# A change to a kernel

A Trainium2 kernel in raw Bass for eight cores. Each change is traced through the code before it is run; then its result is given, and at the end why.

## The inputs

From the reference program:

~~~python
kernel_name = 'mk_conv_seq_d2_conv_nhwc256_r4_4aea4e'
~~~

The reference program's inputs, by name, type and shape, before any split over the cores:

~~~text
x: float32 [32, 56, 56, 64]
L0_conv_kernel: float32 [3, 3, 64]
L1_conv_afno_w1: float32 [2, 16, 4, 32]
L1_conv_afno_b1: float32 [2, 16, 32]
L1_conv_afno_w2: float32 [2, 16, 32, 4]
L1_conv_afno_b2: float32 [2, 16, 4]
L1_conv_wq: float32 [64, 64]
L1_conv_bq: float32 [64]
L1_conv_wk: float32 [64, 64]
L1_conv_bk: float32 [64]
L1_conv_wv: float32 [64, 64]
L1_conv_bv: float32 [64]
L1_conv_lnk_g: float32 [8, 8]
L1_conv_lnk_b: float32 [8, 8]
L1_conv_lnv_g: float32 [8, 8]
L1_conv_lnv_b: float32 [8, 8]
L1_conv_wo: float32 [64, 64]
L1_conv_bo: float32 [64]
L1_conv_w_up: float32 [512, 64]
L1_conv_b_up: float32 [512]
L1_conv_w_down: float32 [64, 512]
L1_conv_b_down: float32 [64]
L1_conv_n1_g: float32 [64]
L1_conv_n1_b: float32 [64]
L1_conv_n2_g: float32 [64]
L1_conv_n2_b: float32 [64]
L1_conv_n3_g: float32 [64]
L1_conv_n3_b: float32 [64]
~~~

## The kernel

This version passes the check below. Parts that the changes do not touch are left out, as marked.

~~~python
from contextlib import ExitStack
import numpy as np
import concourse.bass as bass
import concourse.mybir as mybir
F32 = mybir.dt.float32
F32R = mybir.dt.float32r
ALU = mybir.AluOpType
ACT = mybir.ActivationFunctionType
AX_X = mybir.AxisListType.X
B, H, W, C = 32, 56, 56, 64
CORES = 8
BC = B // CORES
PAIRS = BC // 2
TOK = H * W
KW = W // 2 + 1
FREQ = KW * H
NB, EXP, HEADS = 16, 8, 8
BS, DH = C // NB, C // HEADS
HID = BS * EXP
RELU_DVE = [(5, 6, 7)] + [(0, 3, 6)] * 7
FF = C * EXP
EPS, LAM = 1e-5, 0.01
P = 128
BANK = 512
T2 = 2 * W
NT = H // 2
CH = 8 * W
NCH = TOK // CH
QUARTERS = [(0, 7), (7, 7), (14, 7), (21, 8)]
KW_JOBS = [j for k, n in QUARTERS for j in ((k, 4), (k + 4, n - 4))]
assert sum(n for _, n in QUARTERS) == KW
STEPS = [(0, 0), (0, 1), (1, 0), (2, 0), (3, 0), (1, 1), (2, 1), (3, 1)]
MOVES = [(0, 1, 1, 4), (0, 2, 3, 8), (1, 1, 3, 8)]
HC = 2 * NB * HID // P
ST_BANKS = [(len(STEPS) * HC + g) % 6 for g in range(6)] + [6, 7]
UC = FF // P
# ... lines 37 to 46 stand in the diff
STORES = ((0, 3), (3, 2), (5, 1), (6, 1))
VALUES_DVE = tuple(range(0, KV_JOBS, 3)) + (KV_JOBS - 1,)
NEXT_TAPS = (1, 2, 2, 2, 1, 0, 0)
ZW = KW * 2
DW = 2 * ZW
KP = (KW + 1) // 2
TAPS = [(dy, dx) for dy in range(3) for dx in range(3) if (dy, dx) != (1, 1)]
# ... lines 54 to 90 left out
def laid_out(w):
# ... lines 92 to 106 left out
    for n in range(NB):
        c, blk, half = n // 2, n % 2, n // (NB // 2)
        rows = slice(n * BS - half * (C // 2), (n + 1) * BS - half * (C // 2))
# ... lines 110 to 128 left out
    w_up, w_down = np.asarray(w["L1_conv_w_up"]), np.asarray(w["L1_conv_w_down"])
    out["w_up"] = np.tile(w_up.T, (2, 1))
# ... lines 131 to 153 left out
def build(nc, x, out, groups, places):
    ctx = ExitStack()
    with ctx:
        def sb(name, shape, dt=F32):
            return ctx.enter_context(nc.sbuf_tensor(name, shape, dt))
        stored = ctx.enter_context(nc.semaphore("stored"))
        sems = []
        def sem(name):
            s = ctx.enter_context(nc.semaphore(name))
            sems.append(s)
            return s
        big = sb("big", [P, 2 * 2 * UC * CH])
        used = groups["prep"].shape[1]
        group_sb = {"first": sb("first_w", list(groups["first"].shape)), "kept": sb("kept_w", list(groups["kept"].shape)),
                    "prep": big[:, 0:used]}
# ... lines 169 to 177 stand in the diff
        wo_v, wq_g, gc = sb("wo_v", [P, P]), sb("wq_g", [P, P]), sb("gc", [P, P])
        cb0, qb = sb("cb0", [P, 1]), sb("qb", [P, 1])
        y_b = sb("y_b", [P, 1])
        kvb_col = sb("kvb_col", [P, 2])
        up_b = sb("up_b", [P, UC])
        clip_lo, clip_hi = sb("clip_lo", [P, 1]), sb("clip_hi", [P, 1])
        dc_b, dc_s = sb("dc_b", [P, 1]), sb("dc_s", [P, 1])
        xin = sb("xin", [P, TOK])
        x1 = sb("x1", [P, TOK])
        flat = sb("flat", [P, H * ZW])
        zw = flat[:, :].rearrange("p (k h r) -> p k h r", h=H, r=2)
        x3 = flat[:, 0:TOK]
        tk = sb("tk", [P, 2 * KP * P])
        tk_tile = tk[:, :].rearrange("p (t c) -> p t c", c=P)
        tk_part = tk[:, :].rearrange("p (k r c) -> p k r c", k=KP, c=P)
        parts = sb("parts", [P, 4 * FREQ])
        f_hi, f_lo = (parts[:, n * 2 * FREQ:(n + 1) * 2 * FREQ].bitcast(F32R) for n in range(2))
        ostage = sb("ostage", [P, TOK])
# ... lines 196 to 202 stand in the diff
        kc = big[:, 0, 0:7, :].rearrange("p a b -> p (a b)")[:, 0:6 * BANK].rearrange(
            "p (n c) -> p n c", c=BANK)
        kv_sq = big[:, 1, 0:5, :].rearrange("p a b -> p (a b)")[:, 0:4 * BANK].rearrange(
            "p (n c) -> p n c", c=BANK)
        vhat = sb("vhat", [P, 3, 2, P])
        khat = sb("khat", [P, 3, 2, P + 2])
        sx = sb("sx", [P, 2 * FREQ])
        spec = sx[:, :].rearrange("p (b f) -> p b f", b=2)
        vw = sx[:, :].rearrange("p (h k r) -> p h k r", h=H, r=2)
        sq = sb("sq", [P, 2, BANK])
        clip = sq
        ln_sum, ln_std, ln_rstd = (sb("ln_" + n, [P, NT * 2]) for n in ("sum", "std", "rstd"))
        kv_sum, kv_std = (sb("kv_" + n, [P, 2, BANK // DH]) for n in ("sum", "std"))
# ... lines 216 to 221 left out
        ps = ctx.enter_context(nc.psum_tensor("ps", [P, 8, BANK], F32))
        first_in, top_in, low_in, prep_in, kept_in = (
            sem(n) for n in ("first_in", "top_in", "low_in", "prep_in", "kept_in"))
        diag_out, conv_mm, conv_act, tap_out, conv_pool = (
            sem(n) for n in ("diag_out", "conv_mm", "conv_act", "tap_out", "conv_pool"))
        eps_set, w_mm, w_act, w_sel, w_sign, w_fold_mm = (
            sem(n) for n in ("eps_set", "w_mm", "w_act", "w_sel", "w_sign", "w_fold_mm"))
        ones_out = sem("ones_out")
        x_in, conv_done = sem("x_in"), sem("conv_done")
        ln1_mm, ln1_out, ln1_sq, ln1_sum, ln1_std, ln1_rstd, x_norm = (
            sem(n) for n in ("ln1_mm", "ln1_out", "ln1_sq", "ln1_sum", "ln1_std", "ln1_rstd", "x_norm"))
        dw_mm, dw_out, dc_in, zw_ready, zt_mm, zt_act, zt_dve, dh_mm, fh_out, fl_out = (
            sem(n) for n in ("dw_mm", "dw_out", "dc_in", "zw_ready", "zt_mm", "zt_act", "zt_dve", "dh_mm", "fh_out", "fl_out"))
        v_dve, v_pool = sem("v_dve"), sem("v_pool")
        fh_moved, fl_moved = ([sem(f"{n}_moved{b}") for b in range(2)] for n in ("fh", "fl"))
        m_in = [sem(f"m_in{n}") for n in range(len(MOVES))]
        l1_mm, relu_act, relu_dve, l2_mm, clip_out, spec_out = (
            sem(n) for n in ("l1_mm", "relu_act", "relu_dve", "l2_mm", "clip_out", "spec_out"))
        st_mm, st_act, st_dve, ih_mm, v_out, vt_mm, vt_act, vt_dve, iw_mm, x2_out = (
            sem(n) for n in ("st_mm", "st_act", "st_dve", "ih_mm", "v_out", "vt_mm", "vt_act", "vt_dve", "iw_mm", "x2_out"))
        ln2_mm, ln2_sq, ln2_sum, ln2_std, ln2_rstd, ln2_out, x3_mm, x3_out = (
            sem(n) for n in ("ln2_mm", "ln2_sq", "ln2_sum", "ln2_std", "ln2_rstd", "ln2_out", "x3_mm", "x3_out"))
        kv_mm, kc_out, kv_sqd, kv_summed, kv_stdd, kv_rstdd, k_hat, kv_acc = (
            sem(n) for n in ("kv_mm", "kc_out", "kv_sqd", "kv_summed", "kv_stdd", "kv_rstdd", "k_hat", "kv_acc"))
        kvt_ready, kv_chain, t1_mm, t1_out, mix_mm, mix_ready = (
# ... lines 247 to 254 stand in the diff
            return ps[0:parts, b, 0:n]
        def quarter(n):
            k, m = QUARTERS[n]
            return slice(k * H, (k + m) * H)
        def st_pairs(g):
            return range(2 * g, min(2 * g + 2, KP))
        def moved(b, half, part, ri, f, cols):
            row, ch = part * 64 + ri * 32, b * C + half * 32
            return (f_mov[row:row + 32, 2 * b + half, cols],
                    f[ch:ch + 32, ri * FREQ + cols.start:ri * FREQ + cols.stop])
        def wait_values(eng, t):
            on_dve = sum(job <= t for job in VALUES_DVE)
            if t in VALUES_DVE:
                eng.wait_ge(v_dve, on_dve)
            else:
                eng.wait_ge(v_pool, t + 1 - on_dve)
# ... lines 271 to 279 left out
        def st_copy(k):
            rows, o = min(T2, FREQ - k * T2), (k % 2) * 2 * P
            dst = tk_part[0:rows, k, :, :].rearrange("p r (g c) -> p g r c", c=16)
            src = ps[0:rows, ST_BANKS[k // 2], o:o + 2 * P].rearrange("p (g r c) -> p g r c", r=2, c=16)
            return dst, src
        def wait_relu(eng, job):
            step, c = divmod(job, HC)
            on_dve = sum(len(chunks) for chunks in RELU_DVE[:step]) + sum(d <= c for d in RELU_DVE[step])
            if c in RELU_DVE[step]:
# ... lines 289 to 294 stand in the diff
            else:
                eng.wait_ge(odd, job // 2 + 1)
        def tap_area(t, row, n):
            dy, dx = TAPS[t]
            r0, r1 = max(row, 1 - dy), min(row + n, H + 1 - dy)
            c0, c1 = max(0, 1 - dx), min(W, W + 1 - dx)
            rows = xin[:, :].rearrange("p (h w) -> p h w", w=W)
            return (r0, r1, c0, c1), rows[:, r0 + dy - 1:r1 + dy - 1, c0 + dx - 1:c1 + dx - 1]
        def taps_from(row):
            all_pixels = TAPS.index((0, 1) if row else (2, 1))
            return [all_pixels] + [t for t in range(len(TAPS)) if t != all_pixels]
# ... lines 306 to 316 left out
        def conv_tap(dve, i, row, n):
            to, before, src = tap_regions(i, row, n)
            dve.scalar_tensor_tensor(to, src, tap_weight(i, row), before, ALU.mult, ALU.add).then_inc(conv_done, 1)
# ... lines 320 to 322 left out
        def deviations(act, first, last, done):
            at = slice(first * 8, last * 8)
            act.activation(ln_std[0:T2, at], ln_sum[0:T2, at], ACT.Sqrt, bias=eps[0:T2, :]).then_inc(done, 1)
# ... lines 326 to 328 left out
        def ln1_product(pe, g):
            if g == 0:
                pe.wait_ge(conv_done, len(TAPS))
            if g < 2:
                pe.wait_ge(o_out, LN1_FROM - 1)
            if g == NEXT_DVE:
                pe.wait_ge(conv_pool, len(TAPS))
            if g >= 2:
                pe.wait_ge(ln1_out, g - 1)
            for s in range(4):
                t = 4 * g + s
                mm = pe.matmul(ps[0:T2, NEXT_BANKS[g % 2], s * P:(s + 1) * P], x1[:, t * T2:(t + 1) * T2],
                               wt["k_centre"][:, :], start=True, stop=True)
            mm.then_inc(ln1_mm, 1)
# ... lines 343 to 348 left out
        def ln1_squares_sum(dve, g):
            dve.wait_ge(ln1_sq, g + 1)
            dve.tensor_copy(tk[0:T2, g * BANK:(g + 1) * BANK], bank(NEXT_BANKS[g % 2], BANK, T2)).then_inc(ln1_out, 1)
            squares_sum(dve, g, sq[0:T2, g % 2, :], ln1_sum)
        def ln1_norm(dve, g):
            tiles = tk[0:T2, g * BANK:(g + 1) * BANK].rearrange("p (n c) -> p n c", c=C)
            dve.wait_ge(ln1_out, g + 1)
            dve.tensor_tensor(tiles, tiles, ln_rstd[0:T2, g * 8:(g + 1) * 8].unsqueeze(2).broadcast_to([T2, 8, C]),
                              ALU.mult).then_inc(x_norm, 1)
        DW_BANKS = (2, 3, 4, 7, 5)
        def row_transform(pe, g):
# ... lines 360 to 362 left out
            for s in range(4):
                mm = pe.matmul(ps[:, DW_BANKS[g % 5], s * DW:(s + 1) * DW], tk_tile[0:T2, 4 * g + s, :],
                               wt["k_dft_w"][:, :], start=True, stop=True)
            mm.then_inc(dw_mm, 1)
        def row_transform_copy(act, g):
            act.wait_ge(dw_mm, g + 1)
            act.activation(zw[:, :, 8 * g:8 * g + 8, :].rearrange("p k h r -> p h k r"),
                           bank(DW_BANKS[g % 5], 4 * DW).rearrange("p (h k r) -> p h k r", h=8, r=2), ACT.Copy,
                           scale=col["n1_g"]).then_inc(dw_out, 1)
# ... lines 372 to 379 left out
        def wait_conv(eng, blk):
            for done, pieces, each in ((conv_act, PE_ROWS, 1), (conv_done, DVE_ROWS, len(TAPS)), (conv_pool, POOL_ROWS, len(TAPS))):
                last = [i for i, (row, n) in enumerate(pieces) if row < 8 * blk + 8 and row + n > 8 * blk]
                if last:
                    eng.wait_ge(done, each * (last[-1] + 1))
        def product_place(job):
            return parts[:, (job % PRODUCTS) * CH:(job % PRODUCTS + 1) * CH]
        with nc.Block() as block:
# ... lines 388 to 396 left out
            def _(pool):
# ... lines 398 to 401 left out
                pool.tensor_tensor(y_b[:, :], col["b_down"], col["n3_b"], ALU.add)
                pool.tensor_scalar(dc_b[:, :], col["n1_b"], float(np.sqrt(W)), None, ALU.mult)
                pool.tensor_scalar(dc_s[:, :], col["n1_b"], float(np.sqrt(TOK)), None, ALU.mult)
                for i, (row, n) in enumerate(POOL_ROWS):
                    for t in range(len(TAPS)):
                        job = i * len(TAPS) + t
                        pool.wait_ge(tap_out, job + 1)
                        if t:
# ... lines 410 to 418 stand in the diff
                for n in ("r_lnk_g", "r_lnk_b"):
                    pool.tensor_tensor(wt[n][:, :], wt[n][:, :], wt["k_head_mask"][:, :], ALU.mult)
            @block.tensor
            def _(pe):
                def conv_rows(i):
                    row, n = PE_ROWS[i]
                    pe.wait_ge(top_in, 16)
                    o = bank(CONV_BANKS[i], n * W).rearrange("p (h w) -> p h w", w=W)
                    pe.matmul(o, eye[:, :], xin[:, row * W:(row + n) * W].rearrange("p (h w) -> p h w", w=W),
                              start=True, stop=False)
                    for t in range(len(TAPS)):
                        (r0, r1, c0, c1), src = tap_area(t, row, n)
                        mm = pe.matmul(o[:, r0 - row:r1 - row, c0:c1], diag[:, t * P:(t + 1) * P], src,
                                       start=False, stop=(t == len(TAPS) - 1))
                    mm.then_inc(conv_mm, 1)
                def centre(i):
# ... lines 435 to 437 left out
                    for s in range(4):
                        t = 4 * LN1_ORDER[i] + s
                        mm = pe.matmul(ps[0:T2, LN1_BANKS[i % 4], s * P:(s + 1) * P], x1[:, t * T2:(t + 1) * T2],
                                       wt["k_centre"][:, :], start=True, stop=True)
                    mm.then_inc(ln1_mm, 1)
                def rows_dft(i):
# ... lines 444 to 446 left out
                    for s in range(4):
                        mm = pe.matmul(ps[:, ROW_BANKS[i % 2], s * DW:(s + 1) * DW], tk_tile[0:T2, 4 * LN1_ORDER[i] + s, :],
                                       wt["k_dft_w"][:, :], start=True, stop=True)
                    mm.then_inc(dw_mm, 1)
                def weight_products():
# ... lines 452 to 457 left out
                    for u in range(UC):
                        mm = pe.matmul(ps[:, 2, 3 * P + 3 + u:3 * P + 4 + u], wt["w_up"][:, u * P:(u + 1) * P],
                                       wt["w_n3_b0"][:, :], start=True, stop=True)
                    mm.then_inc(w_mm, 1)
# ... lines 462 to 472 left out
                pe.wait_ge(diag_out, len(TAPS))
# ... lines 474 to 491 left out
            def _(act):
# ... lines 493 to 498 left out
                def tap_products(i, taps):
                    row, n = POOL_ROWS[i]
                    for t in taps:
# ... lines 502 to 505 left out
                        act.activation(tap_product(t, row, n, product_place(job)), src, ACT.Copy,
                                       scale=tap_weight(t, row)).then_inc(tap_out, 1)
                def conv_copy(i):
                    row, n = PE_ROWS[i]
                    act.wait_ge(conv_mm, i + 1)
                    act.activation(x1[:, row * W:(row + n) * W], bank(CONV_BANKS[i], n * W), ACT.Copy).then_inc(conv_act, 1)
# ... lines 512 to 520 left out
                def spectrum_copy(i):
                    act.wait_ge(dw_mm, i + 1)
                    h = 8 * LN1_ORDER[i]
                    act.activation(zw[:, :, h:h + 8, :].rearrange("p k h r -> p h k r"),
                                   bank(ROW_BANKS[i % 2], 4 * DW).rearrange("p (h k r) -> p h k r", h=8, r=2), ACT.Copy,
                                   scale=col["n1_g"]).then_inc(dw_out, 1)
                def weight_sign(part):
                    q = (32, 96)[part]
                    minus = wt["w_l1"][q:q + 32, :].rearrange("p (c o m) -> p c o m", o=2, m=C)[:, :, 0, :]
# ... lines 530 to 542 stand in the diff
                    act.activation(minus, minus, ACT.Copy, scale=-1.0)
                def weight_scales():
                    act.wait_ge(prep_in, 16)
                    act.activation(rest_g[:, :], wt["k_image_rest"][:, :], ACT.Copy, scale=col["n2_g"])
                    act.activation(v_fix[:, :], wt["k_head_rest"][:, :], ACT.Copy, scale=col["lnv_g"])
                    act.activation(v_first[:, :], wt["k_head_first"][:, :], ACT.Copy, scale=col["lnv_b"])
                    act.activation(cb0[:, :], col["bo"], ACT.Identity, bias=col["n2_b"]).then_inc(w_act, 1)
                    act.wait_ge(w_act, 1)
                    act.activation(o_sel[:, :], wt["k_image_first"][:, :], ACT.Copy, scale=cb0[:, :])
                def weight_copies():
                    act.wait_ge(w_mm, 1)
                    for n, name in enumerate(("bk", "bv")):
                        act.activation(kvb_col[:, n:n + 1], ps[:, 2, 3 * P + n:3 * P + n + 1], ACT.Identity, bias=col[name])\
# ... lines 556 to 562 left out
                def bias_copies():
                    act.activation(qb[:, :], ps[:, 2, 3 * P + 2:3 * P + 3], ACT.Identity, bias=col["bq"])
                    act.wait_ge(kept_in, 16)
                    for u in range(UC):
                        cp = act.activation(up_b[:, u:u + 1], ps[:, 2, 3 * P + 3 + u:3 * P + 4 + u], ACT.Identity,
                                            bias=wt["b_up"][:, u:u + 1])
                    cp.then_inc(w_sel, 1)
# ... lines 570 to 583 left out
                up_scale()
                square(1)
                deviation(0)
                square(2)
                layer1_high()
                deviation(1)
# ... lines 590 to 596 stand in the diff
                spectrum_copy(1)
                square(4)
                square(5)
                weight_copies()
                deviation(4)
                square(6)
# ... lines 603 to 613 left out
            def _(dve):
                def taps(i, which):
                    for t in which:
                        if t or i:
                            dve.wait_ge(conv_done, i * len(TAPS) + t)
# ... lines 619 to 657 left out
        for pair in range(PAIRS):
            final = pair == PAIRS - 1
            with nc.Block() as block:
                @block.sync
                def _(sp):
                    if not final:
                        sp.dma_start(xin[:, :], x[pair + 1, :, :]).then_inc(x_in, 16)
# ... lines 665 to 678 left out
                def _(pe):
                    for g, (first, n) in enumerate(KW_JOBS):
                        for i, k in enumerate(range(first, first + n)):
                            mm = pe.transpose(ps[0:T2, g, i * P:(i + 1) * P], flat[:, k * T2:(k + 1) * T2], eye[:, :])
                        mm.then_inc(zt_mm, 1)
                    for g, (first, n) in enumerate(KW_JOBS):
                        wait_shared(pe, zt_act, zt_dve, g)
                        for i, k in enumerate(range(first, first + n)):
                            mm = pe.matmul(ps[:, g, i * T2:(i + 1) * T2], tk_tile[0:T2, k, :],
# ... lines 688 to 708 left out
                    def layer2(step):
# ... lines 710 to 716 left out
                        for odd in range(2):
                            for q in range(4):
                                c = 2 * q + odd
                                mm = pe.matmul(ps[32 * q:32 * q + 32, 6 + step % 2, 0:cols],
# ... lines 721 to 723 left out
                    def spectrum_transposes(g):
# ... lines 725 to 731 left out
                        for k in st_pairs(g):
                            n = min(T2, FREQ - k * T2)
                            for b in range(2):
                                o = ((k % 2) * 2 + b) * P
                                mm = pe.transpose(ps[0:n, ST_BANKS[g], o:o + P], spec[:, b, k * T2:k * T2 + n], eye[:, :])
# ... lines 737 to 747 left out
                    for g in range(8):
                        wait_shared(pe, st_act, st_dve, g)
                        for k in st_pairs(g):
                            n = min(T2, FREQ - k * T2)
                            o = (k % 2) * 2 * T2
                            for part, name in enumerate(("k_idft_re", "k_idft_im")):
                                mm = pe.matmul(ps[:, ST_BANKS[g], o:o + 2 * n], tk_part[0:n, k, part, :],
                                               wt[name][0:n, 0:2 * n], start=(part == 0), stop=(part == 1))
                        mm.then_inc(ih_mm, 1)
                    pe.wait_ge(v_out, 8)
                    for g in range(NT // 4):
                        for s in range(4):
                            t = 4 * g + s
                            mm = pe.transpose(ps[0:DW, g, s * P:(s + 1) * P], sx[:, t * DW:(t + 1) * DW], eye[:, :])
                        mm.then_inc(vt_mm, 1)
                    def kv(t):
                        pe.wait_ge(x3_out, min(t + 1, NCH))
                        if t >= 6:
                            pe.wait_ge(kc_out, t - 5)
                        for s in range(2):
                            at = (2 * t + s) * T2
                            mm = pe.matmul(ps[0:T2, t % 6, s * 2 * P:(s + 1) * 2 * P], x3[:, at:at + T2],
                                           kv_w[:, :], start=True, stop=True)
                        mm.then_inc(kv_mm, 1)
                    def kv_products(t):
                        pe.wait_ge(k_hat, t + 1)
                        wait_values(pe, t)
                        for s in range(2):
                            mm = pe.matmul(bank(6, P + 2), vhat[0:T2, t % 3, s, :], khat[0:T2, t % 3, s, :],
                                           start=(t == 0 and s == 0), stop=(t == KV_JOBS - 1 and s == 1))
                        mm.then_inc(kv_acc, 1)
                    for t in range(NT // 4 + 5):
                        if t < NT // 4:
                            wait_shared(pe, vt_act, vt_dve, t)
                            for s in range(4):
                                mm = pe.matmul(ps[:, t, s * T2:(s + 1) * T2], tk_tile[0:DW, 4 * t + s, :],
                                               wt["k_idft_w"][:, :], start=True, stop=True)
                            mm.then_inc(iw_mm, 1)
                        if 2 <= t < NT // 4 + 2:
                            g = t - 2
                            pe.wait_ge(x2_out, g + 1)
                            for s in range(4):
                                at = (4 * g + s) * T2
                                mm = pe.matmul(ps[0:T2, g, s * P:(s + 1) * P], x1[:, at:at + T2],
                                               wt["k_centre"][:, :], start=True, stop=True)
                            mm.then_inc(ln2_mm, 1)
                        if t >= 5:
# ... lines 795 to 797 left out
                            for s in range(4):
                                mm = pe.transpose(ps[:, g, s * T2:(s + 1) * T2], tk_tile[0:T2, 4 * g + s, :],
                                                  eye[0:T2, 0:T2])
                            mm.then_inc(x3_mm, 1)
# ... lines 802 to 806 left out
                        if t >= KV_LAG:
                            kv_products(t - KV_LAG)
                    pe.wait_ge(kvt_ready, 1)
                    pe.matmul(bank(0, P), kvt[:, :], wo_v[:, :], start=True, stop=True).then_inc(t1_mm, 1)
                    pe.wait_ge(t1_out, 1)
# ... lines 812 to 822 stand in the diff
                    for g in range(NT // 4):
                        for s in range(4):
                            mm = pe.matmul(ps[0:T2, g, s * P:(s + 1) * P], x3[:, (4 * g + s) * T2:(4 * g + s + 1) * T2], mix[:, :],
                                           start=True, stop=True)
                        mm.then_inc(x4_mm, 1)
                        if g == 4:
                            u_transposes(0)
                    def up(c, jobs):
                        for j in jobs:
                            job, (u, b) = c * 2 * UC + j, divmod(j, 2)
                            if UP_BANKS[job] in UP_BANKS[:job]:
# ... lines 834 to 849 stand in the diff
                                pe.wait_ge(o_out, c - 1)
                        for b in range(2):
                            mm = pe.matmul(ps[b * C:(b + 1) * C, DOWN_BANKS[c], 0:CH],
                                           wt["w_down"][:, u * C:(u + 1) * C], m_hid[:, c % 2, 2 * u + b, :],
                                           start=(u == 0), stop=(u == UC - 1))
# ... lines 855 to 870 stand in the diff
                        pe.wait_ge(gelu_out, NCH * 2 * UC)
                        pe.wait_ge(o_out, LN1_FROM)
                        for g in range(NT // 4):
                            row_transform(pe, g)
                @block.scalar
                def _(act):
                    for g in range(0, 8, 2):
                        first, n = KW_JOBS[g]
                        act.wait_ge(zt_mm, g + 1)
                        act.activation(tk_tile[0:T2, first:first + n, :],
                                       bank(g, n * P, T2).rearrange("p (k c) -> p k c", c=P), ACT.Copy).then_inc(zt_act, 1)
                    for g, (first, n) in enumerate(KW_JOBS):
# ... lines 883 to 886 left out
                        act.activation(hi, bank(g, n * T2).rearrange("p (k r h) -> p k r h", r=2, h=H),
                                       ACT.Copy).then_inc(fh_out, 1)
                        if g == 1:
                            act.wait_ge(fh_out, 2)
                            for half in range(2):
                                for ri in range(2):
                                    dst, src = moved(0, half, 0, ri, f_hi, quarter(0))
                                    act.activation(dst, src, ACT.Copy).then_inc(fh_moved[0], 1)
                    for step in range(len(STEPS)):
# ... lines 896 to 898 left out
                        for c in (c for c in range(HC) if c not in RELU_DVE[step]):
                            job = step * HC + c
                            act.wait_ge(l1_mm, job + 1)
                            act.activation(f_hid[:, step % 2, c, 0:cols], bank(job % 6, cols), ACT.Relu,
                                           bias=wt["b_l1"][:, c:c + 1]).then_inc(relu_act, 1)
                    for g in range(0, 8, 2):
                        act.wait_ge(st_mm, g + 1)
                        for k in st_pairs(g):
                            cp = act.activation(*st_copy(k), ACT.Copy)
                        cp.then_inc(st_act, 1)
                    for g in range(0, NT // 4, 2):
                        act.wait_ge(vt_mm, g + 1)
                        act.activation(tk[0:DW, g * BANK:(g + 1) * BANK], bank(g, BANK, DW), ACT.Copy).then_inc(vt_act, 1)
# ... lines 912 to 917 left out
                    def kv_copy(t):
# ... lines 919 to 921 left out
                        act.activation(kc[0:T2, t % 6, :], bank(t % 6, BANK, T2), ACT.Copy).then_inc(kc_out, 1)
# ... lines 923 to 928 left out
                    for t in range(NT // 4 + 3):
                        if t < NT // 4:
# ... lines 931 to 933 left out
                            act.activation(sq[0:T2, t % 2, :], bank(t, BANK, T2), ACT.Square, scale=C ** -0.5).then_inc(ln2_sq, 1)
# ... lines 935 to 937 left out
                        if t >= 3:
                            g = t - 3
                            act.wait_ge(x3_mm, g + 1)
                            act.activation(x3[:, g * CH:(g + 1) * CH], bank(g, CH), ACT.Copy).then_inc(x3_out, 1)
# ... lines 942 to 949 left out
                        kv_deviation(t)
                        if t + 2 < KV_JOBS:
                            kv_copy(t + 2)
                    def ln3_square(g):
                        act.wait_ge(x4_mm, g + 1)
# ... lines 955 to 974 stand in the diff
                        if g >= 1:
# ... lines 976 to 982 stand in the diff
                        for j in range(2 * UC):
                            job = c * 2 * UC + j
# ... lines 985 to 994 stand in the diff
                    if not final:
                        act.wait_ge(ln1_sum, NT // 4)
                        deviations(act, 0, NT // 4, ln1_std)
                        for g in range(NT // 4):
                            row_transform_copy(act, g)
                @block.vector
                def _(dve):
                    for g in range(1, 8, 2):
                        first, n = KW_JOBS[g]
                        dve.wait_ge(zt_mm, g + 1)
                        dve.tensor_copy(tk_tile[0:T2, first:first + n, :],
                                        bank(g, n * P, T2).rearrange("p (k c) -> p k c", c=P)).then_inc(zt_dve, 1)
                    dve.wait_ge(dh_mm, 1)
                    dve.tensor_scalar(ps[:, 0, 0:1], ps[:, 0, 0:1], dc_s[:, :], None, ALU.add).then_inc(dc_in, 1)
                    for g, (first, n) in enumerate(KW_JOBS):
# ... lines 1010 to 1012 left out
                        dve.tensor_tensor(lo, bank(g, n * T2).rearrange("p (k r h) -> p k r h", r=2, h=H), hi,
                                          ALU.subtract).then_inc(fl_out, 1)
# ... lines 1015 to 1026 left out
                    dve.tensor_scalar(zw[:, 0, :, 0], zw[:, 0, :, 0], dc_b[:, :], None, ALU.add).then_inc(zw_ready, 1)
                    for step in range(len(STEPS) + 1):
                        if step < len(STEPS):
# ... lines 1030 to 1032 left out
                            for c in RELU_DVE[step]:
                                job = step * HC + c
                                dve.wait_ge(l1_mm, job + 1)
                                dve.tensor_scalar(f_hid[:, step % 2, c, 0:cols], bank(job % 6, cols), wt["b_l1"][:, c:c + 1],
                                                  0.0, ALU.add, ALU.max).then_inc(relu_dve, 1)
                        if step >= 1:
# ... lines 1039 to 1045 left out
                            dve.tensor_tensor(spec[:, b, quarter(n)], src, clip[:, step % 2, 0:cols],
                                              ALU.subtract).then_inc(spec_out, 1)
                    for g in range(1, 8, 2):
                        dve.wait_ge(st_mm, g + 1)
                        for k in st_pairs(g):
                            cp = dve.tensor_copy(*st_copy(k))
                        cp.then_inc(st_dve, 1)
                    dve.wait_ge(zw_ready, 1)
                    for g in range(8):
                        n = min(4, KW - 4 * g)
                        rows = vw[:, :, 4 * g:4 * g + n, :].rearrange("p h k r -> p k h r")
                        dve.wait_ge(ih_mm, g + 1)
                        dve.tensor_tensor(rows, bank(ST_BANKS[g], n * T2).rearrange("p (k h r) -> p k h r", h=H, r=2),
                                          zw[:, 4 * g:4 * g + n, :, :], ALU.add).then_inc(v_out, 1)
                    for g in range(1, NT // 4, 2):
                        dve.wait_ge(vt_mm, g + 1)
                        dve.tensor_copy(tk[0:DW, g * BANK:(g + 1) * BANK], bank(g, BANK, DW)).then_inc(vt_dve, 1)
# ... lines 1063 to 1081 left out
                    for t in range(NT // 4 + 3):
                        if t < NT // 4:
                            at = slice(t * CH, (t + 1) * CH)
                            dve.wait_ge(iw_mm, t + 1)
                            dve.tensor_tensor(x1[:, at], bank(t, CH), x1[:, at], ALU.add).then_inc(x2_out, 1)
# ... lines 1087 to 1110 left out
                    dve.tensor_tensor(kv_masked[:, :], bank(6, P), gk[:, :], ALU.mult).then_inc(kv_chain, 1)
                    dve.wait_ge(kv_chain, 1)
                    dve.scalar_tensor_tensor(kvt[:, :], bk[:, :], ps[:, 6, P:P + 1], kv_masked[:, :],
                                             ALU.mult, ALU.add).then_inc(kvt_ready, 1)
                    dve.wait_ge(t1_mm, 1)
                    dve.tensor_copy(t1[:, :], bank(0, P)).then_inc(t1_out, 1)
                    dve.wait_ge(mix_mm, 1)
                    dve.tensor_tensor(mix[:, :], bank(1, P), gc[:, :], ALU.add).then_inc(mix_ready, 1)
# ... lines 1119 to 1121 left out
                    def ln3_norm(g):
                        dve.wait_ge(ln3_std, g + 1)
                        inverses(dve, g, g + 1, ln3_rstd)
                        dve.wait_ge(ln3_rstd, LN3_ORDER.index(g) + 1)
                        dve.tensor_tensor(
                            tk[0:T2, g * BANK:(g + 1) * BANK].rearrange("p (n c) -> p n c", c=C),
# ... lines 1128 to 1142 stand in the diff
                        dve.wait_ge(res_out, c + 1)
                        dve.tensor_tensor(ostage[:, at], bank(DOWN_BANKS[c], CH), ostage[:, at], ALU.add).then_inc(o_out, 1)
                    for g in range(NT // 4):
# ... lines 1146 to 1161 stand in the diff
                                    dve.wait_ge(x_in, 16)
                                    dve.wait_ge(ln2_mm, NT // 4)
                                else:
                                    dve.wait_ge(conv_done, t)
                                conv_tap(dve, t, 0, 8 * NEXT_DVE)
                            taps_done += NEXT_TAPS[c]
                        if c >= 1 and (final or c < LN1_FROM):
                            output(c - 1)
                        if not final:
                            for u in range(UC):
                                if c >= LN1_FROM and u == UC - 1:
# ... lines 1173 to 1183 left out
                def _(pool):
# ... lines 1185 to 1189 left out
                    for t in range(NT // 4):
                        pool.wait_ge(iw_mm, t + 1)
                        pool.memset(tk[0:T2, t * BANK:(t + 1) * BANK].rearrange("p (n c) -> p n c", c=C)[:, :, 0:1], 1.0)\
                            .then_inc(ones_out, 1)
                    for t in range(KV_JOBS):
                        pool.wait_ge(kv_rstdd, t + 1)
                        pool.wait_ge(kc_out, t + 1)
                        if t >= 3:
                            pool.wait_ge(kv_acc, t - 2)
                        src, by = head_tiles(t, 0)
                        pool.tensor_tensor(khat[0:T2, t % 3, :, 0:P].rearrange("p s (h d) -> p s h d", d=DH), src,
# ... lines 1201 to 1211 stand in the diff
                                pool.wait_ge(conv_pool, t)
# ... lines 1213 to 1218 stand in the diff
            def _(sp):
                sp.wait_ge(stored, 16 * PAIRS * len(STORES))
def kernel(**inputs):
    import concourse.bacc as _bacc
    from concourse.bass_utils import run_bass_kernel_spmd as _run
    nc = _bacc.Bacc("TRN2", target_bir_lowering=False, num_devices=CORES)
    images = np.asarray(inputs["x"]).reshape(CORES, PAIRS, 2, TOK, C).transpose(0, 1, 2, 4, 3)
# ... lines 1226 to 1228 left out
    groups = {n: nc.dram_tensor(f"in_{n}_dram", a.shape, F32, kind="ExternalInput").ap() for n, a in joined.items()}
# ... lines 1230 to 1235 left out
~~~

## The check

Each version is built for the chip and then run in the instruction-level simulator with its race detector on. The run must end, and the outputs must be finite and agree with the reference within bounds. A version can fail by a data race, a semaphore race, a deadlock, NaN or inf, wrong values, a read of memory that it has not written, or a refusal by the build. The simulator fills memory that was never written with NaN and refuses most reads of bytes that still belong to an earlier tile.

## Change 1, to the kernel above

~~~diff
--- before.py
+++ after.py
@@ -37,10 +37,13 @@
 KV_JOBS = NT // 2
 KV_AHEAD, KV_LAG = 6, 6
 LN1_FROM = NCH - 2
-XT_BANKS = (0, 1)
-DOWN_BANKS = (7, 6, 7, 6, 7, 1, 0)
-UP_FIRST = [7, 2, 7, 2, 3, 4, 7, 2]
-UP_BANKS = UP_FIRST + [2 + (job - len(UP_FIRST) + 1) % 3 for job in range(len(UP_FIRST), NCH * 2 * UC)]
+XT_BANK = 0
+DOWN_BANKS = (7, 6, 7, 6, 7, 0, 1)
+UP_FIRST = [7, 2, 1, 3, 4, 2, 1, 3]
+UP_LAST = [2, 3, 4, 7]
+UP_BANKS = UP_FIRST + [1 + (job + 3) % 4 for job in range(len(UP_FIRST), NCH * 2 * UC - len(UP_LAST))] + UP_LAST
+U_SLOTS = 3
+U_ACT = 2
 LN3_ORDER = (0, 2, 1, 3, 4, 5, 6)
 NEXT_BANKS = (5, 6)
 NEXT_DVE = NCH - 2
@@ -169,9 +172,9 @@
         wt = {n: group_sb[group][0:shape[0], at:at + shape[1]] for n, (group, at, shape) in places.items()}
         eye = wt["k_eye"]
         v_fix, v_first, wo_c, rest_g, k_sel, v_sel, o_sel = (big[:, used + n * P:used + (n + 1) * P] for n in range(7))
-        kv_c, up_g = big[:, used + 7 * P:used + 9 * P], big[:, used + 9 * P:used + 9 * P + FF]
+        kv_c = big[:, used + 7 * P:used + 9 * P]
         l1_hi, l1_lo = sb("l1_hi", [P, HC * P], F32R), sb("l1_lo", [P, HC * P], F32R)
-        up_hi, up_lo = sb("up_hi", [P, FF], F32R), sb("up_lo", [P, FF], F32R)
+        up_w = sb("up_w", [P, FF])
         col = {n: wt["w_cols"][:, i:i + 1] for i, n in enumerate(
             ["n1_g", "n1_b", "n2_g", "n2_b", "n3_g", "n3_b", "bq", "bk", "bv", "bo", "lnv_g", "lnv_b", "b_down"])}
         kv_w = sb("kv_w", [P, 2 * P])
@@ -196,7 +199,7 @@
         diag = ostage[:, 0:len(TAPS) * P]
         mov = sb("mov", [P, 4 * FREQ], F32R)
         f_mov = mov[:, :].rearrange("p (q f) -> p q f", f=FREQ)
-        u_mov = mov[:, 0:4 * CH].rearrange("p (n b t) -> p n b t", b=2, t=CH)
+        u_sb = sb("u_sb", [P, U_SLOTS, CH])
         big = big[:, :].rearrange("p (n u t) -> p n u t", n=2, t=CH)
         f_hid = big
         m_hid = big
@@ -247,8 +250,8 @@
             sem(n) for n in ("kvt_ready", "kv_chain", "t1_mm", "t1_out", "mix_mm", "mix_ready"))
         x4_mm, ln3_sq, ln3_sum, ln3_std, ln3_rstd, ln3_out = (
             sem(n) for n in ("x4_mm", "ln3_sq", "ln3_sum", "ln3_std", "ln3_rstd", "ln3_out"))
-        ut_mm, hi_out, lo_out, up_mm, gelu_out, down_mm, res_out, o_out = (
-            sem(n) for n in ("ut_mm", "hi_out", "lo_out", "up_mm", "gelu_out", "down_mm", "res_out", "o_out"))
+        ut_mm, u_act, u_dve, up_mm, gelu_out, down_mm, res_out, o_out = (
+            sem(n) for n in ("ut_mm", "u_act", "u_dve", "up_mm", "gelu_out", "down_mm", "res_out", "o_out"))
         all_sems = range(sems[0].num, sems[-1].num + 1)
         assert len(all_sems) == len(sems)
         def bank(b, n, parts=P):
@@ -289,6 +292,15 @@
                 eng.wait_ge(relu_dve, on_dve)
             else:
                 eng.wait_ge(relu_act, job + 1 - on_dve)
+        def wait_u(eng, c):
+            if c < U_ACT:
+                eng.wait_ge(u_act, c + 1)
+            else:
+                eng.wait_ge(u_dve, c + 1 - U_ACT)
+        def wait_u_slot(eng, c):
+            if c >= U_SLOTS:
+                eng.wait_ge(up_mm, 2 * UC * (c - U_SLOTS + 1))
+                eng.wait_ge(res_out, c - U_SLOTS + 1)
         def wait_shared(eng, even, odd, job):
             if job % 2 == 0:
                 eng.wait_ge(even, job // 2 + 1)
@@ -410,9 +422,8 @@
                             pool.wait_ge(conv_pool, job)
                         to, before, _ = tap_regions(t, row, n)
                         pool.tensor_tensor(to, before, tap_product(t, row, n, product_place(job)), ALU.add).then_inc(conv_pool, 1)
-                pool.wait_ge(w_sign, 4)
+                pool.wait_ge(w_sign, 3)
                 pool.tensor_tensor(l1_lo[:, :], wt["w_l1"][:, :], l1_hi[:, :], ALU.subtract)
-                pool.tensor_tensor(up_lo[:, :], up_g[:, :], up_hi[:, :], ALU.subtract)
                 pool.wait_ge(kept_in, 16)
                 pool.tensor_scalar(clip_lo[:, :], wt["b_l2"][:, :], -1.0, -LAM, ALU.mult, ALU.add)
                 pool.tensor_scalar(clip_hi[:, :], wt["b_l2"][:, :], -1.0, LAM, ALU.mult, ALU.add)
@@ -530,13 +541,10 @@
                     act.wait_ge(prep_in, 16)
                     act.activation(minus, minus, ACT.Copy, scale=-1.0).then_inc(w_sign, 1)
                 def up_scale():
-                    act.activation(up_g[:, :], wt["w_up"][:, :], ACT.Copy, scale=col["n3_g"]).then_inc(w_sign, 1)
+                    act.activation(up_w[:, :], wt["w_up"][:, :], ACT.Copy, scale=col["n3_g"])
                 def layer1_high():
                     act.wait_ge(w_sign, 2)
-                    act.activation(l1_hi[:, :], wt["w_l1"][:, :], ACT.Copy)
-                def up_high():
-                    act.wait_ge(w_sign, 3)
-                    act.activation(up_hi[:, :], up_g[:, :], ACT.Copy).then_inc(w_sign, 1)
+                    act.activation(l1_hi[:, :], wt["w_l1"][:, :], ACT.Copy).then_inc(w_sign, 1)
                 def layer2_sign():
                     act.wait_ge(kept_in, 16)
                     minus = wt["w_l2"][64:128, :].rearrange("p (c o m) -> p c o m", o=2, m=16)[:, :, 0, :]
@@ -590,7 +598,6 @@
                 tap_products(1, range(6, len(TAPS)))
                 square(3)
                 deviation(2)
-                up_high()
                 spectrum_copy(0)
                 weight_scales()
                 deviation(3)
@@ -812,11 +819,10 @@
                     pe.matmul(bank(1, P), wq_g[:, :], t1[:, :], start=True, stop=True).then_inc(mix_mm, 1)
                     def u_transposes(c):
                         pe.wait_ge(ln3_out, LN3_ORDER.index(c) + 1)
-                        if c >= 2:
-                            pe.wait_ge(res_out, c - 1)
-                            pe.wait_ge(lo_out, c - 1)
+                        if c >= 1:
+                            wait_u(pe, c - 1)
                         for s in range(4):
-                            mm = pe.transpose(ps[:, XT_BANKS[c % 2], s * T2:(s + 1) * T2], tk_tile[0:T2, 4 * c + s, :],
+                            mm = pe.transpose(ps[:, XT_BANK, s * T2:(s + 1) * T2], tk_tile[0:T2, 4 * c + s, :],
                                               eye[0:T2, 0:T2])
                         mm.then_inc(ut_mm, 1)
                     pe.wait_ge(mix_ready, 1)
@@ -834,16 +840,19 @@
                                 pe.wait_ge(gelu_out, job - UP_BANKS[:job][::-1].index(UP_BANKS[job]))
                             elif UP_BANKS[job] < NT // 4:
                                 pe.wait_ge(ln3_out, LN3_ORDER.index(UP_BANKS[job]) + 1)
+                            if job >= len(UP_BANKS) - len(UP_LAST) and UP_BANKS[job] in DOWN_BANKS:
+                                pe.wait_ge(o_out, 5)
                             if j == 0:
-                                pe.wait_ge(hi_out, c + 1)
-                                pe.wait_ge(lo_out, c + 1)
-                            m, o = u_mov[:, c % 2, b, :], bank(UP_BANKS[job], CH)
-                            pe.matmul(o, up_hi[:, u * P:(u + 1) * P], m, start=True, stop=False)
-                            pe.matmul(o, up_lo[:, u * P:(u + 1) * P], m, start=False, stop=True).then_inc(up_mm, 1)
+                                wait_u(pe, c)
+                            rows = slice(b * C, (b + 1) * C)
+                            pe.matmul(bank(UP_BANKS[job], CH), up_w[rows, u * P:(u + 1) * P], u_sb[rows, c % U_SLOTS, :],
+                                      start=True, stop=True).then_inc(up_mm, 1)
                     def down(c, u):
                         pe.wait_ge(gelu_out, 2 * UC * c + 2 * u + 2)
-                        if u == 0 and DOWN_BANKS[c] in XT_BANKS:
-                            pe.wait_ge(res_out, c + 1)
+                        if u == 0 and DOWN_BANKS[c] == XT_BANK:
+                            wait_u(pe, NCH - 1)
+                        elif u == 0 and c == NCH - 1:
+                            pe.wait_ge(gelu_out, len(UP_BANKS) - UP_BANKS[::-1].index(DOWN_BANKS[c]))
                         elif u == 0:
                             pe.wait_ge(gelu_out, len(UP_FIRST) - UP_FIRST[::-1].index(7))
                             if c >= 2:
@@ -855,16 +864,20 @@
                         if u == UC - 1:
                             mm.then_inc(down_mm, 1)
                     for c in range(NCH):
-                        for u in range(UC):
-                            up(c, (2 * u, 2 * u + 1))
+                        for half in range(2):
+                            us = (2 * half, 2 * half + 1)
+                            for u in us:
+                                up(c, (2 * u, 2 * u + 1))
+                            if half == 0 and c + 1 < NCH:
+                                u_transposes(c + 1)
+                            if (c, half) == (LN1_FROM, 0) and not final:
+                                pe.wait_ge(ln3_out, NT // 4)
+                            for u in us:
+                                if (c - LN1_FROM) * UC + u in range(NT // 4) and not final:
+                                    ln1_product(pe, (c - LN1_FROM) * UC + u)
                             if c >= 1:
-                                down(c - 1, u)
-                            if u == 0 and c + 1 < NCH:
-                                u_transposes(c + 1)
-                            if (c, u) == (LN1_FROM, 0) and not final:
-                                pe.wait_ge(ln3_out, NT // 4)
-                            if (c - LN1_FROM) * UC + u in range(NT // 4) and not final:
-                                ln1_product(pe, (c - LN1_FROM) * UC + u)
+                                for u in us:
+                                    down(c - 1, u)
                     for u in range(UC):
                         down(NCH - 1, u)
                     if not final:
@@ -955,20 +968,10 @@
                         if g >= 2:
                             act.wait_ge(ln3_sum, g - 1)
                         act.activation(sq[0:T2, g % 2, :], bank(g, BANK, T2), ACT.Square, scale=C ** -0.5).then_inc(ln3_sq, 1)
-                    def high_parts(c):
+                    def u_copy(c):
                         act.wait_ge(ut_mm, c + 1)
-                        if c >= 2:
-                            act.wait_ge(up_mm, 2 * UC * (c - 1))
-                        for b in range(2):
-                            rows = slice(b * C, (b + 1) * C)
-                            cp = act.activation(u_mov[rows, c % 2, b, :], ps[rows, XT_BANKS[c % 2], 0:CH], ACT.Copy)
-                        cp.then_inc(hi_out, 1)
-                    def residual(c):
-                        if c == 0 and pair > 0:
-                            act.wait_ge(stored, 16 * len(STORES) * pair)
-                        act.wait_ge(lo_out, c + 1)
-                        act.activation(ostage[:, c * CH:(c + 1) * CH], bank(XT_BANKS[c % 2], CH), ACT.Identity,
-                                       bias=y_b[:, :], scale=col["n3_g"]).then_inc(res_out, 1)
+                        wait_u_slot(act, c)
+                        act.activation(u_sb[:, c % U_SLOTS, :], bank(XT_BANK, CH), ACT.Copy).then_inc(u_act, 1)
                     for g in range(NT // 4 + 1):
                         if g < NT // 4:
                             ln3_square(g)
@@ -976,7 +979,7 @@
                             act.wait_ge(ln3_sum, g)
                             deviations(act, g - 1, g, ln3_std)
                         if g == 4:
-                            high_parts(0)
+                            u_copy(0)
                     for c in range(NCH):
                         if c >= 2:
                             act.wait_ge(down_mm, c - 1)
@@ -985,10 +988,8 @@
                             act.wait_ge(up_mm, job + 1)
                             act.activation(m_hid[:, c % 2, j, :], bank(UP_BANKS[job], CH), ACT.Gelu,
                                            bias=up_b[:, j // 2:j // 2 + 1]).then_inc(gelu_out, 1)
-                            if j == (2 if c else 1) and c + 1 < NCH:
-                                high_parts(c + 1)
-                            if j == 4:
-                                residual(c)
+                            if j == 3 and c + 1 < U_ACT:
+                                u_copy(c + 1)
                             g = (c - LN1_FROM) * UC + (j - 3) // 2
                             if not final and j % 2 == 1 and 0 <= g < NT // 4:
                                 ln1_square(act, g)
@@ -1128,15 +1129,10 @@
                             bank(g, BANK, T2).rearrange("p (n c) -> p n c", c=C),
                             ln_rstd[0:T2, g * 8:(g + 1) * 8].unsqueeze(2).broadcast_to([T2, 8, C]), ALU.mult)\
                            .then_inc(ln3_out, 1)
-                    def low_parts(c):
-                        dve.wait_ge(hi_out, c + 1)
-                        if c >= 2:
-                            dve.wait_ge(up_mm, 2 * UC * (c - 1))
-                        for b in range(2):
-                            rows, other = slice(b * C, (b + 1) * C), slice((1 - b) * C, (2 - b) * C)
-                            cp = dve.tensor_tensor(u_mov[other, c % 2, b, :], ps[rows, XT_BANKS[c % 2], 0:CH],
-                                                   u_mov[rows, c % 2, b, :], ALU.subtract)
-                        cp.then_inc(lo_out, 1)
+                    def u_copy(c):
+                        dve.wait_ge(ut_mm, c + 1)
+                        wait_u_slot(dve, c)
+                        dve.tensor_copy(u_sb[:, c % U_SLOTS, :], bank(XT_BANK, CH)).then_inc(u_dve, 1)
                     def output(c):
                         at = slice(c * CH, (c + 1) * CH)
                         dve.wait_ge(down_mm, c + 1)
@@ -1146,16 +1142,12 @@
                         ln3_squares_sum(g)
                         if g == 1:
                             ln3_norm(0)
-                        if g == 4:
-                            low_parts(0)
                     for g in LN3_ORDER[1:]:
                         ln3_norm(g)
-                        if g == LN3_ORDER[-3]:
-                            low_parts(1)
                     taps_done = 0
                     for c in range(NCH):
-                        if 2 <= c + 1 < NCH:
-                            low_parts(c + 1)
+                        if U_ACT <= c + 1 < NCH:
+                            u_copy(c + 1)
                         if not final:
                             for t in range(taps_done, taps_done + NEXT_TAPS[c]):
                                 if t == 0:
@@ -1201,11 +1193,22 @@
                                            by.broadcast_to([T2, 2, P // DH, DH]), ALU.mult).then_inc(k_hat, 1)
                         if t not in VALUES_DVE:
                             norm_values(pool, t, v_pool)
-                    if not final:
+                    def residual(c):
+                        if c == 0 and pair > 0:
+                            pool.wait_ge(stored, 16 * len(STORES) * pair)
+                        wait_u(pool, c)
+                        pool.tensor_scalar(ostage[:, c * CH:(c + 1) * CH], u_sb[:, c % U_SLOTS, :], col["n3_g"], y_b[:, :],
+                                           ALU.mult, ALU.add).then_inc(res_out, 1)
+                    if final:
+                        for c in range(NCH):
+                            residual(c)
+                    else:
                         rows = (8 * NEXT_DVE, H - 8 * NEXT_DVE)
                         pool.wait_ge(x_in, 16)
                         pool.wait_ge(ln2_mm, NT // 4)
                         for t in range(len(TAPS)):
+                            if t >= 3:
+                                residual(t - 3)
                             to, before, src = tap_regions(t, *rows)
                             product = tap_product(t, *rows, tap_p[:, :])
                             if t:
@@ -1213,6 +1216,8 @@
                             pool.tensor_scalar(product, src, tap_weight(t, rows[0]), None, ALU.mult).then_inc(tap_out, 1)
                             pool.wait_ge(tap_out, t + 1)
                             pool.tensor_tensor(to, before, product, ALU.add).then_inc(conv_pool, 1)
+                        for c in range(len(TAPS) - 3, NCH):
+                            residual(c)
             nc.all_engine_barrier(sems_to_clear=all_sems)
         with nc.Block() as block:
             @block.sync
~~~

### Trace

1. The diff in order.
- Constants: `XT_BANK = 0`, `DOWN_BANKS = (7, 6, 7, 6, 7, 0, 1)`, new `UP_FIRST`, `UP_LAST`, `UP_BANKS`, `U_SLOTS = 3`, `U_ACT = 2`.
- SBUF: `up_g`, `up_hi`, `up_lo`, `u_mov` go; `up_w` [P, 512] and `u_sb` [P, 3, 448] come.
- Semaphores: `hi_out`, `lo_out` become `u_act`, `u_dve`. Helpers `wait_u`, `wait_u_slot`.
- Pool, first block: waits `w_sign` 3, no `up_lo`. ACT: `up_scale` writes `up_w` with no increment, `layer1_high` increments, `up_high` goes.
- PE: `u_transposes` all into bank 0; up products in fp32, K = 64; `down` waits; main loop by halves.
- ACT: `u_copy` for chunks 0 and 1, no `residual`. DVE: `u_copy` for 2 to 6.
- Pool: `residual`, between the taps when not final.

2. `w_sign`. Two `weight_sign` parts give 2, `layer1_high` waits 2 and gives 3. The printed list runs `up_scale()` ... `layer1_high()` with no sign call between, and the old wait of 2 counted only the signs. Pool waits 3, so `l1_hi` is complete before `l1_lo`. A `w_sign` wait in the left-out lines cannot be checked.

3. `up_w` is written in the first block and read by PE in the pair blocks. Can it be read early? `l1_lo` likewise crosses that block boundary without an increment, and `up_hi` had no PE wait. The ends of these blocks join the engines. `up_w` is its own buffer, so gelu's writes into `big` do not touch it.

4. Space. Old up buffers: 2 x 2048 = 4096 B. New: 2048 + 3 x 448 x 4 = 5376, total 7424. Growth is 3328 B. The printed buffers sum roughly: big 28672, xin/x1/ostage 37632, flat 12992, tk 15360, parts and mov 51968, l1 8192, vhat/khat 6192, sx 12992, sq 4096. That is about 178 KB (decimal) before the up buffers. The widths of `first_w`, `kept_w` and the left-out tensors are not shown, so the total stays open; a moderate risk.

5. Up product. `up_w[rows, ...]` and `u_sb[rows, slot, :]` both start at partition 0 or 64, and the output is 128 x 448 fp32, inside one bank. `out["w_up"] = np.tile(w_up.T, (2, 1))` puts the weights in both halves, so image b uses its own copy. `col["n3_g"]` scaled all 128 rows before too. The value is n3_g * w_up times u, exact fp32 rather than split. Dtypes match: all F32. The two row tiles may overlap in time; the Trainium skill (PSUM page) forbids two row tiles on one bank at once. Adjacent jobs have distinct banks, and reuse waits for a gelu.

6. Bank list. Jobs 0-7: 7,2,1,3,4,2,1,3. Job 8: 1 + 11 % 4 = 4, then 1,2,3,4,... Job 48: 4, 49: 1, 50: 2, 51: 3. Jobs 52-55: 2,3,4,7; the length is 56.
First uses: job 1 waits `ln3_out` 2, job 2 waits 3, job 3 waits 4, job 4 waits 5, each the norm of that bank's chunk. Job 5 (bank 2): 5 - 3 = 2, so gelu 1 is done. Job 8 waits gelu 5, job 52 waits 51. Job 55 waits gelu 1 and `o_out` 5, which means output 4 has read bank 7.

7. Bank 0. `u_transposes(0)` waits `ln3_out` 1, and norm 0 was the last reader of bank 0. `u_transposes(c)` then waits `wait_u(c - 1)`: c = 1 needs `u_act` 1, c = 3 needs `u_dve` 1, c = 6 needs `u_dve` 4. The copy is the only reader of the bank now, since the residual reads `u_sb`. `down(5, 0)` waits `wait_u(pe, 6)`, `u_dve` 5. Closed.

8. Other down banks. `down(0)`: `gelu_out` at least 8 - 7 = 1, so bank 7 is drained. `down(1)` to bank 6: was norm 6 read out? PE has passed `wait_u(2)`, `u_dve` 1, raised by a DVE copy that stands after every `ln3_norm` on a strict FIFO queue; closed. `down(2)` to `down(4)` wait `o_out` 1, 2, 3. `down(6)` in bank 1: 56 - 6 = 50, gelu of job 49 done. `ln1_product(0)` and `(1)` wait `o_out` 4, so bank 6 is drained after output 3.

9. Slots of `u_sb`. `u_copy(3)` overwrites slot 0 after `up_mm` 8 and `res_out` 1; `u_copy(6)` after `up_mm` 32 and `res_out` 4. Both readers, PE and Pool, are covered. In the next pair the block end and barrier cover it.

10. Does the start progress? ACT at g = 4 waits `ut_mm` 1; PE issues it after the x4 product 4 and needs norm 0, which DVE does at g = 1. At c = 0 PE issues jobs 0-3, then `u_transposes(1)`, with `u_act` 1 already given. ACT does `u_copy(1)` after gelu 3, whose producer precedes those transposes by one place. Jobs 5-7 need gelu 2, 3, 4. At c = 1 PE waits `u_act` 2, given. DVE `u_copy(2)` at c = 1 waits `ut_mm` 3, issued in half 0; `output(0)` follows.

11. Pool and DVE as a cycle? DVE `u_copy(3)` needs `res_out` 1; Pool gives it after taps 0-2, which need `x_in` and `ln2_mm` only, plus `stored` in pair 1. `residual(4)` needs `u_dve` 3 and precedes tap 7; `u_copy(4)` needs `res_out` 2. `len(TAPS)` is 8, so t = 3..7 gives residuals 0-4 and `range(5, 7)` gives 5 and 6: seven, in order. `conv_pool` 8 is needed only by `ln1_product(5)` at c = 6. No cycle.

12. Halves in c = 5, 6, not final. c = 5: jobs 40-43, `u_transposes(6)`, products 0 and 1, down(4) first half, jobs 44-47, products 2 and 3, rest of down(4). Product 3 waits `ln1_out` 2; ACT squares 0 at j = 3 and 1 at j = 5. DVE's output(4) waits for the end of down(4), now behind product 3. Are sums 0 and 1 before output(4)? The printed `u == UC - 1` places something at u = 3 after three earlier trips; the body is left out, and these trips likely hold sums 0 and 1. At c = 6 job 55 waits `o_out` 5, and output(4) needs only down(4), complete in c = 5, and `res_out` 5. Product 6 waits `ln1_out` 5, sum 4, likely at a trip before u = 3. No cycle in printed lines.

13. `tk`: `ln1_squares_sum(0)` overwrites chunk 0 after product 0, which PE issues behind `u_transposes(6)`; matmuls complete in order. Closed.

14. Residual on Pool: two [P, 1] fp32 scalars, SBUF only, so legal away from PSUM. It computes u * n3_g + y_b, the same as the Identity form. `ostage` in pair 1 waits `stored` 64. `output(c)` waits `res_out` c + 1.

15. Main-loop gelu at c >= 2 waits `down_mm` c - 1; down(0) ends c = 1 on PE, before any job whose bank needs gelu 17. Row transforms wait gelu 56 and `o_out` 5 before bank 7.

16. No fault found. The riskiest new access is bank 7 by job 55, closed by `pe.wait_ge(o_out, 5)`. The remaining doubts are the DVE order inside c >= 5 and the SBUF total. The forecast is a pass.

Verdict before the run: it passes the check (chance of passing: 85 in 100).

### Result

The version passed the check. It also gave the right result on a Trainium2 chip.

## Why change 1 passed

A near version failed with a data race:

~~~text
PsumBankConflict: PSUM bank conflict (core 0): PE WRITE(ps) and the earlier DVE READ(ps) both use PSUM bank 7, partitions 0-31, and nothing orders them: the earlier instruction is DVE instruction #247 and engine PE is only synchronized with DVE instructions through #243.
Prior Instruction I-2508 : DVE TensorTensor wait:S[res_out]>=7 out=[dt.float32@ostage_set+2688:[[3136, 128], [1, 448]]] in=[dt.float32@ps_set+3584:[[4096, 128], [1, 448]], dt.float32@ostage_set+2688:[[3136, 128], [1, 448]]] op=AluOpType.add  update:S[o_out]++1
[cut]
~~~

From that version to this one:

~~~diff
--- before.py
+++ after.py
@@ -39,7 +39,8 @@
 LN1_FROM = NCH - 2
 XT_BANK = 0
-DOWN_BANKS = (7, 6, 7, 6, 7, 0, 7)
+DOWN_BANKS = (7, 6, 7, 6, 7, 0, 1)
 UP_FIRST = [7, 2, 1, 3, 4, 2, 1, 3]
-UP_BANKS = UP_FIRST + [1 + (job + 3) % 4 for job in range(len(UP_FIRST), NCH * 2 * UC)]
+UP_LAST = [2, 3, 4, 7]
+UP_BANKS = UP_FIRST + [1 + (job + 3) % 4 for job in range(len(UP_FIRST), NCH * 2 * UC - len(UP_LAST))] + UP_LAST
 U_SLOTS = 3
 U_ACT = 2
@@ -840,4 +841,6 @@
                             elif UP_BANKS[job] < NT // 4:
                                 pe.wait_ge(ln3_out, LN3_ORDER.index(UP_BANKS[job]) + 1)
+                            if job >= len(UP_BANKS) - len(UP_LAST) and UP_BANKS[job] in DOWN_BANKS:
+                                pe.wait_ge(o_out, 5)
                             if j == 0:
                                 wait_u(pe, c)
@@ -849,4 +852,6 @@
                         if u == 0 and DOWN_BANKS[c] == XT_BANK:
                             wait_u(pe, NCH - 1)
+                        elif u == 0 and c == NCH - 1:
+                            pe.wait_ge(gelu_out, len(UP_BANKS) - UP_BANKS[::-1].index(DOWN_BANKS[c]))
                         elif u == 0:
                             pe.wait_ge(gelu_out, len(UP_FIRST) - UP_FIRST[::-1].index(7))
~~~

The tightest place is the end of the non-final pair. `row_transform` writes `DW_BANKS = (2, 3, 4, 7, 5)` after waiting for `gelu_out` 56 and `pe.wait_ge(o_out, LN1_FROM)`, which is `o_out` 5. That wait covers output(0) to output(4), but not output(5) or output(6). Lines 360 to 362 of `row_transform` are left out, so they may hold a further wait, but the message shows that output(6) stays unordered. The line that keeps it right is `DOWN_BANKS = (7, 6, 7, 6, 7, 0, 1)`: the two outputs outside that wait read banks 0 and 1, which no row transform writes.

The near version put chunk 6 in bank 7. Its message names the DVE read with `res_out` 7, `ps_set+3584` (bank 7) and `ostage_set+2688` (chunk 6), so this is output(6). The PE write is unnamed, but the printed code leaves one candidate: between down(6) and the barrier PE issues only the row transforms, and of these only row transform 3 writes bank 7 (`DW_BANKS[3]`).

The other edits fit the up jobs around chunk 6 in bank 1. `UP_LAST` keeps jobs 52 to 55 off bank 1, whose last up job is 49, and down(6) waits for `gelu_out` 56 - 6 = 50. The first line of `down` already asks for 50 at c = 6, u = 0, so with this list the added wait asks for nothing more. Job 55 takes bank 7 after `o_out` 5, so output(4) has read it.

The deciding rule, from the message and the PSUM skill page, is that accesses by two engines to one bank and quadrant must be ordered.

The trace in hindsight. The forecast was right. Steps 6, 8 and 15 carry it: the bank list, the `gelu_out` 50 wait, and `o_out` 5 before bank 7. Step 15 did not say that outputs 5 and 6 lie outside that wait, nor that their banks 0 and 1 are absent from `DW_BANKS`, which makes them safe whatever the left-out waits are. Step 16 named job 55 as the riskiest access, not this one.

Step 11 is false: "which need `x_in` and `ln2_mm` only, plus `stored` in pair 1". The taps also wait on `tap_out` and `conv_pool`. With `PAIRS` = 2 they run only in pair 0, while the `stored` wait sits in residual(0) of pair 1.

Step 12 inferred the DVE order from left-out lines. Step 4's total and step 2's unseen `w_sign` waits stayed open too; the pass settles all three for the check.

To carry over. When a change reassigns PSUM banks, list for the last chunks every reader that the next phase's semaphore wait does not cover, and check that the next phase writes none of their banks.
